# A change to a kernel

A Trainium2 kernel in Tile. Each change is traced through the code before it is run; then its result is given, and at the end why.

## The inputs

From the reference program:

~~~python
kernel_name = 'mk_adaln_attn_ffn_d2_seqx_r4_0cb072'
~~~

The reference program's inputs, by name, type and shape:

~~~text
x: float32 [8, 512, 256]
condB_tauraws: float32 [8]
cond_256: float32 [8, 64]
condB_bn2: float32 [8]
cond_1024: float32 [8, 256]
itok_B_0_7: int32 [8]
itok_B_0_6: int32 [8]
L0_cond_tau_ctx: float32 []
L0_cond_Wg: float32 [256, 512]
L0_cond_bg: float32 [256]
L0_cond_Wn1: float32 [64, 256]
L0_cond_bn1: float32 [64]
L0_cond_Wsoma: float32 [256, 256]
L0_cond_bsoma: float32 [256]
L0_cond_Wtemp: float32 [256, 256]
L0_cond_btemp: float32 [256]
L0_cond_Wout: float32 [256, 256]
L0_cond_gamma: float32 [256]
L0_cond_beta: float32 [256]
L0_attn_W_in: float32 [1024, 256]
L0_attn_conv_w: float32 [512, 1, 4]
L0_attn_conv_b: float32 [512]
L0_attn_W_x: float32 [96, 512]
L0_attn_W_dt: float32 [512, 64]
L0_attn_b_dt: float32 [512]
L0_attn_A_raw: float32 [16, 512]
L0_attn_D: float32 [512]
L0_attn_W_out: float32 [256, 512]
L0_cond2_weight: float32 [8, 256, 256]
L0_cond2_bias: float32 [8, 256]
L0_ffn_Wg: float32 [256, 8]
L0_ffn_bg: float32 [8]
L0_ffn_W1: float32 [8, 256, 512]
L0_ffn_b1: float32 [8, 512]
L0_ffn_W2: float32 [8, 512, 256]
L0_ffn_b2: float32 [8, 256]
L1_cond_wi: float32 [1024, 256]
L1_cond_wo: float32 [256, 1024]
L1_cond_common_wi_a: float32 [16, 256]
L1_cond_common_wi_b: float32 [1024, 16]
L1_cond_common_wo_a: float32 [16, 1024]
L1_cond_common_wo_b: float32 [256, 16]
L1_cond_experts_wi_a: float32 [8, 16, 256]
L1_cond_experts_wi_b: float32 [8, 1024, 16]
L1_cond_experts_wo_a: float32 [8, 16, 1024]
L1_cond_experts_wo_b: float32 [8, 256, 16]
L1_attn_Wq: float32 [512, 256]
L1_attn_Wk: float32 [512, 256]
L1_attn_Wv: float32 [2048, 256]
L1_cond2_down_w: float32 [8, 256, 128]
L1_cond2_down_b: float32 [8, 128]
L1_cond2_up_w: float32 [8, 128, 256]
L1_cond2_up_b: float32 [8, 256]
L1_cond2_ln_g: float32 [8, 256]
L1_cond2_ln_b: float32 [8, 256]
L1_ffn_Wg: float32 [256, 32]
L1_ffn_W1: float32 [32, 256, 128]
L1_ffn_W2: float32 [32, 128, 256]
L1_ffn_W3: float32 [32, 256, 128]
L1_ffn_Ws1: float32 [256, 256]
L1_ffn_Ws2: float32 [256, 256]
L1_ffn_Ws3: float32 [256, 256]
~~~

## The kernel

This version passes the check below. Parts that the changes do not touch are left out, as marked.

~~~python
from contextlib import ExitStack, nullcontext
import numpy as np
import concourse.bass as bass
import concourse.tile as tile
from concourse import mybir
from concourse.masks import make_identity
from concourse._compat import with_exitstack
F32 = mybir.dt.float32
I32 = mybir.dt.int32
AF = mybir.ActivationFunctionType
ALU = mybir.AluOpType
AX = mybir.AxisListType
PSUM = bass.MemoryType.PSUM
P = 128
NB = 8
T = 512
C = 256
KC = C // P
EPS = 1e-5
U32 = mybir.dt.uint32
BF16 = mybir.dt.bfloat16
TS = 256
FAR = float(1 << 20)
E2, K2 = 8, 2
E4, K4, CAP4 = 32, 4, 2048
RW2, RW4 = C + 2 * K2, C + 2 * K4
# ... lines 27 to 33 stand in the diff
    ("tau", 9), ("bn2c", 1), ("fbg", 8), ("bg", 2), ("bsoma", 2), ("btemp", 2), ("gamma", 2),
    ("beta", 2), ("bn1", 1), ("convw", 16), ("convb", 4), ("bdt", 4), ("D", 4), ("A", 64),
    ("blend", 16),
):
    _COLS[_name] = (_n, _n + _w)
    _n += _w
NCOLS = _n
@with_exitstack
def adaln_attn_ffn_kernel(ctx: ExitStack, tc: tile.TileContext, d: dict, out: bass.AP):
    nc = tc.nc
    ts = bass.ts
    const = ctx.enter_context(tc.tile_pool(name="const", bufs=1))
    ident = const.tile([P, P], F32, tag="ident", name="ident")
    make_identity(nc, ident)
    onesdiv = const.tile([P, P], F32, tag="onesdiv", name="onesdiv")
    nc.vector.memset(onesdiv, 1.0 / C)
    one = const.tile([P, 1], F32, tag="one", name="one")
    nc.vector.memset(one, 1.0)
    epst = const.tile([P, 1], F32, tag="epst", name="epst")
    nc.vector.memset(epst, EPS)
    ids = const.tile([1, 2 * NB], I32, tag="ids", name="ids")
    nc.sync.dma_start(ids[:, 0:NB], d["id7"])
    nc.sync.dma_start(ids[:, NB : 2 * NB], d["id6"])
    cols = const.tile([P, NCOLS], F32, tag="cols", name="cols")
    nc.sync.dma_start(cols, d["cols"])
    def col(name, i=0, n=1, p=P):
        a = _COLS[name][0] + i
        return cols[:p, a : a + n]
    def mm(o, pairs):
        for i, (lhsT, rhs) in enumerate(pairs):
            nc.tensor.matmul(o, lhsT, rhs, start=(i == 0), stop=(i == len(pairs) - 1))
    def rep(a, n):
        return a[:, None, :].to_broadcast([a.shape[0], n, a.shape[1]])
    def dynamic(b, which):
        return nc.sync.value_load(ids[0:1, which * NB + b : which * NB + b + 1], min_val=0, max_val=7)
    def layernorm(pool, ps_tile, o, bufs=1):
        mean = ps_tile()
        mm(mean, [(onesdiv, o[:, k, :]) for k in range(KC)])
        cen = pool.tile([P, KC, T], F32, tag="ln_c", name="ln_c", bufs=bufs)
        nc.vector.tensor_tensor(cen, o, rep(mean, KC), ALU.subtract)
        yield 1
        sq = pool.tile([P, KC, T], F32, tag="ln_q", name="ln_q", bufs=bufs)
        nc.gpsimd.tensor_tensor(sq, cen, cen, ALU.mult)
        var = ps_tile()
        mm(var, [(onesdiv, sq[:, k, :]) for k in range(KC)])
        rstd = pool.tile([P, T], F32, tag="ln_r", name="ln_r", bufs=bufs)
        nc.scalar.activation(rstd, var, AF.Sqrt, bias=epst)
        nc.vector.reciprocal(rstd, rstd)
        return cen, rstd
    def softmax(pool, lg, E, scale):
        mx = pool.tile([P, 4], F32, tag="sm_m", name="sm_m")
        nc.vector.tensor_reduce(mx, lg, AX.X, ALU.max)
        pr = pool.tile([P, 4, E], F32, tag="sm_p", name="sm_p")
        nc.vector.tensor_tensor(pr, lg, mx[:, :, None].to_broadcast([P, 4, E]), ALU.subtract)
        nc.scalar.activation(pr, pr, AF.Exp, scale=scale)
        sm = pool.tile([P, 4], F32, tag="sm_s", name="sm_s")
        nc.vector.tensor_reduce(sm, pr, AX.X, ALU.add)
        nc.vector.reciprocal(sm, sm)
        nc.vector.tensor_tensor(pr, pr, sm[:, :, None].to_broadcast([P, 4, E]), ALU.mult)
        return pr
    dram = ctx.enter_context(tc.tile_pool(name="dram", bufs=1, space=bass.MemoryType.DRAM))
# ... lines 95 to 103 left out
    nc.vector.tensor_scalar(later, iota_t, iota_p, -1.0, ALU.is_lt, ALU.mult)
    zeros = dram.tile([P, 16 * (C + 8)], F32, name="zeros", tag="zeros")
    fills = []
    def table(name, n, w, zero=True):
# ... lines 108 to 111 left out
        for i in range(n // (16 * P)):
            fills.append((v[i], zeros[:, 0 : 16 * w]))
        return t
    def last_of(engine):
        return next(i for i in reversed(nc.cur_bb.bb.instructions) if i.engine == engine)
    def filling(pieces):
        first = E2 * len(GROUPS[0]) * T // (16 * P)
        z = const.tile([P, 132], F32, tag="z", name="z")
        nc.vector.memset(z, 0.0)
        nc.sync.dma_start(zeros.rearrange("p (r f) -> p r f", f=132), z[:, None, :].to_broadcast([P, 32, 132]))
        for n, c in enumerate(pieces):
            if fills and n % 4 == 1 and (n > 44 or n < 4 * first):
# ... lines 124 to 129 stand in the diff
            out=table_, out_offset=bass.IndirectOffsetOnAxis(ap=idx, axis=0), in_=src, in_offset=None,
            bounds_check=n - 1, oob_is_err=False,
        )
        if group in members:
            tc.declare_no_dep(i.ins, group=group, reason="unique rows")
# ... lines 135 to 140 stand in the diff
            tc.add_manual_dep(f.ins, m.name, SYNC)
        return f.ins
    def load_after(f, to, src):
        i = nc.sync.dma_start(to, src).ins
        tc.add_manual_dep(i, f.name, SYNC)
        return i
    def behind(ins):
        return tc.issue_after(ins) if ins is not None else nullcontext()
    def interleave(gens, skew):
        gens, active, step = iter(gens), [], 0
        while True:
            g = next(gens, None) if step % skew == 0 else None
            if g is not None:
# ... lines 154 to 156 left out
            for g in list(active):
                c = next(g, None)
                if c is None:
# ... lines 160 to 163 left out
    def Counts(pool, E):
        t = pool.tile([P, NB + 1, E], F32, tag="counts", name="counts")
        nc.vector.memset(t[:, 0, :], 0.0)
        return t
    def dispatch(b, c, ti, dest0, counts, pool, ps_tile, ps_turn, E, K, cap, tab, group):
# ... lines 169 to 178 left out
        with nc.allow_low_precision("zeros and ones"):
            nc.vector.tensor_reduce(sel, oh.rearrange("p a k e -> p a e k"), AX.X, ALU.add)
        for h in range(2):
            pt = ps_turn()
            for a in range(2):
                for k in range(KC):
                    nc.tensor.transpose(pt[:, C * a + P * k : C * a + P * (k + 1)], c[:, k, ts(2 * h + a, P)], ident)
            nc.any.tensor_copy(row[:, 2 * h : 2 * h + 2, 0:C], pt.rearrange("p (a c) -> p a c", a=2))
        yield 2
        pt = ps_tile()
# ... lines 189 to 196 left out
        nc.vector.tensor_tensor(oh, oh, pos[:, :, None, :].to_broadcast([P, 4, K, E]), ALU.mult)
        pk = pool.tile([P, 4, K], F32, tag="pk", name="pk")
        nc.vector.tensor_reduce(pk, oh, AX.X, ALU.add)
        sl = pool.tile([P, 4, K], F32, tag="sl", name="sl")
        nc.vector.tensor_scalar(sl, pk, float(cap), FAR, ALU.is_gt, ALU.mult)
# ... lines 202 to 208 left out
    def schedule(total, pool, ps_tile, E, cap, NT):
# ... lines 210 to 214 left out
        nc.vector.tensor_scalar(edge, iota_e[:, 0 : cap // TS], float(TS), None, ALU.mult)
        nc.vector.tensor_tensor(
            ge, n[:, :, None].to_broadcast([P, E, cap // TS]), edge[:, None, :].to_broadcast([P, E, cap // TS]), ALU.is_gt)
        nc.vector.tensor_reduce(nt, ge, AX.X, ALU.add)
        end = pool.tile([P, E], F32, tag="sc_e", name="sc_e")
        nc.vector.tensor_tensor_scan(end, one.to_broadcast([P, E]), nt, 0.0, ALU.mult, ALU.add)
        start = pool.tile([P, E], F32, tag="sc_s", name="sc_s")
        nc.vector.tensor_tensor(start, end, nt, ALU.subtract)
        te = pool.tile([P, 2], F32, tag="sc_te", name="sc_te")
        nc.vector.tensor_scalar(end, end, iota_p, None, ALU.is_le)
        nc.vector.tensor_reduce(te[:, 0:1], end, AX.X, ALU.add)
        nc.vector.scalar_tensor_tensor(start, start, iota_p, start, ALU.is_le, ALU.mult)
        nc.vector.tensor_reduce(te[:, 1:2], start, AX.X, ALU.max)
        nc.vector.tensor_tensor(te[:, 1:2], iota_p, te[:, 1:2], ALU.subtract)
        nc.vector.scalar_tensor_tensor(te[:, 1:2], te[:, 0:1], float(cap // TS), te[:, 1:2], ALU.mult, ALU.add)
        nc.vector.tensor_scalar(te[:, 1:2], te[:, 1:2], float(E * cap // TS - 1), None, ALU.min)
        dg = pool.tile([P, P], F32, tag="sc_dg", name="sc_dg")
        nc.vector.tensor_scalar(dg, ident, te[:, 0:1], float(C), ALU.mult, ALU.mult)
        pt = ps_tile()
        mm(pt[:, 0:NT], [(onesdiv, dg[:, 0:NT])])
# ... lines 235 to 237 left out
        mm(pr[0:1, 0:NT], [(te[:, 1:2], ident[:, 0:NT])])
        rows = pool.tile([1, 2 * NT], I32, tag="sc_row", name="sc_row")
        nc.vector.tensor_scalar(rows[:, 0:NT], teb[0:1, :], float(E - 1), None, ALU.min)
        nc.vector.tensor_copy(rows[:, NT : 2 * NT], pr[0:1, 0:NT])
        return rows, teb
    def tokens_in(pool, ps_tile, xt, bufs=3):
        pt = ps_tile()
        for k in range(KC):
            for j in range(2):
                nc.tensor.transpose(pt[:, TS * k + P * j : TS * k + P * (j + 1)], xt[:, j, ts(k, P)], ident)
        xT = pool.tile([P, KC, TS], F32, tag="xT", name="xT", bufs=bufs)
        nc.scalar.copy(xT.rearrange("p k t -> p (k t)"), pt)
        return xT
    def tokens_out(pool, xt, ys, te, K, tok, n, group):
        m = pool.tile([P, 2, K], F32, tag="to_m", name="to_m", bufs=3)
        nc.vector.scalar_tensor_tensor(m, xt[:, :, C : C + K], te, xt[:, :, C + K : C + 2 * K], ALU.is_equal, ALU.mult)
        dst = pool.tile([P, 2], F32, tag="to_d", name="to_d", bufs=3)
        nc.vector.tensor_reduce(dst, m, AX.X, ALU.add)
# ... lines 256 to 259 left out
    def gather(r, b, pool, yts, wts, K, tok, f, tags=(("tg", 2), ("tacc", 2))):
        tokv = tok.rearrange("(t p k) c -> t p k c", p=P, k=K)
        for a in range(4):
            g = pool.tile([P, K, C], F32, tag=tags[0][0], name="tg", bufs=tags[0][1])
            load_after(f, g, tokv[4 * r + a])
            acc = pool.tile([P, C], F32, tag=tags[1][0], name="tacc", bufs=tags[1][1])
            nc.scalar.activation(acc, g[:, 0, :], AF.Identity, scale=wts[:, b, a, 0:1])
            for k in range(1, K):
                nc.vector.scalar_tensor_tensor(acc, g[:, k, :], wts[:, b, a, k : k + 1], acc, ALU.mult, ALU.add)
            for k in range(KC):
                nc.tensor.transpose(yts[k][:, ts(a, P)], acc[:, ts(k, P)], ident)
        return yts
    def split3(pool, src, outs, p0, p1):
# ... lines 273 to 281 stand in the diff
    wts4 = const.tile([P, NB, 4, K4], F32, tag="wts4", name="wts4")
    three = const.tile([96, 32], BF16, tag="three", name="three")
    nc.vector.tensor_tensor(three, ident[0:96, 0:32], ident[0:96, 32:64], ALU.add)
    nc.vector.tensor_tensor(three, three, ident[0:96, 64:96], ALU.add)
    def dests(K):
        t = const.tile([P, 4, K], F32, tag=f"dest{K}", name="dest")
        nc.gpsimd.iota(t, pattern=[[P * K, 4], [1, K]], base=-(1 << 20), channel_multiplier=K,
                       allow_small_or_imprecise_dtypes=True)
        return t
    dest2, dest4 = dests(K2), dests(K4)
    xa = [dram.tile([P, KC, T], F32, name=f"xa{b}", tag=f"xa{b}") for b in range(NB)]
    xb = [dram.tile([P, KC, T], F32, name=f"xb{b}", tag=f"xb{b}") for b in range(NB)]
    tab2, tok2 = [], []
    def tables():
        for q, bs in enumerate(GROUPS):
            tab2.append(table(f"tab2_{q}", E2 * len(bs) * T, RW2))
            tok2.append(table(f"tok2_{q}", len(bs) * T * K2, C, zero=False))
        return table("tab4", E4 * CAP4, RW4), table("tok4", NB * T * K4, C)
    done = set()
    def thread_x(wp, wk, ps):
# ... lines 302 to 305 left out
        def gx():
            return ps.tile([P, T], F32, tag="gx", name="gx", bufs=2)
        rows = {}
        def get_row(b):
            t = wk.tile([P, KC, T], F32, tag="x", name="x")
            nc.sync.dma_start(t, d["x"][b])
            rows[b] = t
        get_row(0)
        Wn1 = load("Wn1", [P, KC, 64])
        Wn2 = load("Wn2", [64, 8])
        Wg = load("Wg", [P, 2 * KC, C])
        Wsoma = load("Wsoma", [P, KC, C])
        Wtemp = load("Wtemp", [P, KC, C])
        Wout = load("Wout", [P, KC, C])
        W_in = load("W_in", [P, KC, 1024])
        W_x = load("W_x", [P, 4, 96])
        W_dt = load("W_dt", [64, 512])
        W_out = load("W_out", [P, 4, C])
        alpha = wp.tile([P, 9], F32, tag="alpha", name="alpha")
        nc.scalar.activation(alpha, col("tau", 0, 9), AF.Sigmoid, scale=-1.0)
        A = wp.tile([P, 16, 4], F32, tag="Aexp", name="Aexp")
        nc.scalar.activation(A, col("A", 0, 64).rearrange("p (j n) -> p j n", j=16), AF.Exp)
        nc.vector.tensor_scalar(A, A, -1.0, None, ALU.mult)
        blend = wp.tile([P, KC, 8], F32, tag="blend", name="blend")
        bm = wp.tile([P, KC], F32, tag="bm", name="bm")
        nc.vector.tensor_reduce(bm, col("blend", 0, 16).rearrange("p (k e) -> p k e", k=KC), AX.X, ALU.max)
        nc.vector.tensor_tensor(
            blend, col("blend", 0, 16).rearrange("p (k e) -> p k e", k=KC),
            bm[:, :, None].to_broadcast([P, KC, 8]), ALU.subtract,
        )
        nc.scalar.activation(blend, blend, AF.Exp)
        nc.vector.tensor_reduce(bm, blend, AX.X, ALU.add)
        nc.vector.reciprocal(bm, bm)
        nc.vector.tensor_tensor(blend, blend, bm[:, :, None].to_broadcast([P, KC, 8]), ALU.mult)
        wb = wp.tile([P, 8], F32, tag="wb", name="wb")
        cb = wp.tile([P, 4], F32, tag="cb", name="cb")
        def prepare():
            for k in range(KC):
                nc.vector.tensor_reduce(bm[:, k : k + 1], Wout[:, k, :], AX.X, ALU.add)
                nc.vector.tensor_scalar(bm[:, k : k + 1], bm[:, k : k + 1], 1.0 / C, None, ALU.mult)
                nc.vector.tensor_scalar(Wout[:, k, :], Wout[:, k, :], bm[:, k : k + 1], None, ALU.subtract)
            pt = gx()
            for j in range(8):
                mm(pt[:, j : j + 1], [(W_in[:, k, ts(j, P)], col("beta", k)) for k in range(KC)])
            nc.vector.tensor_copy(wb, pt[:, 0:8])
            for k in range(KC):
                nc.vector.tensor_scalar(W_in[:, k, :], W_in[:, k, :], col("gamma", k), None, ALU.mult)
            for j in range(4):
                nc.vector.scalar_tensor_tensor(
                    cb[:, j : j + 1], wb[:, j : j + 1], col("convw", 4 * j + 3), col("convb", j), ALU.mult, ALU.add)
        xps = []
        for i in range(2):
            t = wp.tile([P, T + 3], F32, tag=f"xp{i}", name=f"xp{i}")
            nc.gpsimd.memset(t[:, 0:3], 0.0)
# ... lines 360 to 399 stand in the diff
                        tr, alpha[:, 1 + i : 2 + i].to_broadcast([P, T]), gm[:, k, :], 0.0, ALU.mult, ALU.add)
                    if i == 0:
                        nc.vector.tensor_scalar(temporal[:, k, :], tr, blend[:, k, 0:1], None, ALU.mult)
# ... lines 403 to 496 stand in the diff
        def states(g):
            return quads[:, g].rearrange("k n c -> k (n c)")
        packs = [dram.tile([4, P, 2, T], F32, name=f"pack{i}", tag=f"pack{i}") for i in range(2)]
        xzs = [dram.tile([P, 4, 2, T], F32, name=f"xzs{i}", tag=f"xzs{i}") for i in range(2)]
        got, B4s = {}, {}
        def get_pack(b, j, k):
            t = wk.tile([P, 2, T], F32, tag="pack", name="packed", bufs=5)
            src = packs[b % 2][j, 32 * k : 32 * k + 32]
            nc.sync.dma_start(t, src[None].to_broadcast([4, 32, 2, T]))
            got[b, j, k] = t
        def get_B4(b, g):
            pt = gx()
            mm(pt, [(states(g), rows[b])])
            t = wk.tile([P, T], F32, tag="B4", name="B4", bufs=4)
            nc.scalar.copy(t, pt)
            B4s[b, g] = t
        fold = wp.tile([P, 32], F32, tag="fold", name="fold")
# ... lines 514 to 607 stand in the diff
        cap = n * T
        def g():
            return ps.tile([P, T], F32, tag="g", name="g", bufs=2)
        def acc():
            return ps.tile([P, T], F32, tag="acc", name="acc", bufs=2)
        with ExitStack() as ph:
            wp = ph.enter_context(tc.tile_pool(name=f"w2_{q}", bufs=1))
            pr2 = ph.enter_context(ExitStack())
            wk = pr2.enter_context(tc.tile_pool(name=f"r2_{q}", bufs=2))
            FC = 4
            fWg = wp.tile([P, KC, E2], F32, tag="fWg", name="fWg")
            nc.sync.dma_start(fWg, d["fWg"])
            counts = Counts(wp, E2)
            def route(r, b):
                x = wk.tile([P, KC, T], F32, tag="x2", name="x2")
                nc.sync.dma_start(x, xa[b])
# ... lines 624 to 626 left out
                cb = wk.tile([P, KC], F32, tag="cb", name="cb")
                nc.sync.dma_start(cb, d["c2b"][bass.ds(s, 1)].rearrange("s p k -> p (s k)"))
                c2 = wk.tile([P, KC, T], F32, tag="c2", name="c2")
                for e in range(KC):
                    pt = g()
                    mm(pt, [(cw[:, k, ts(e, P)], x[:, k, :]) for k in range(KC)])
                    nc.vector.tensor_scalar(c2[:, e, :], pt, cb[:, e : e + 1], None, ALU.add)
# ... lines 634 to 636 left out
                for a in range(4):
                    mm(lp[:, a, :], [(c2[:, k, ts(a, P)], fWg[:, k, :]) for k in range(KC)])
                lg = wk.tile([P, 4, E2], F32, tag="lg", name="lg")
                nc.vector.tensor_tensor(lg, lp, rep(col("fbg", 0, 8), 4), ALU.add)
# ... lines 641 to 651 left out
                nc.vector.tensor_tensor(wts2[:, b], top[:, :, 0:K2], sm[:, :, None].to_broadcast([P, 4, K2]), ALU.mult)
                for _ in dispatch(r, c2, ti, dest2, counts, wk, g, acc, E2, K2, cap, tab, f"tab2_{q}"):
                    yield 4
                yield 4
            for r, b in enumerate(bs):
                yield from route(r, b)
# ... lines 658 to 660 left out
            wk = ph.enter_context(tc.tile_pool(name=f"k2_{q}", bufs=2))
            NT = (n * T * K2 + E2 * (TS - 1)) // TS
            tiles, teb = schedule(counts[:, n, :], wp, g, E2, cap, NT)
            yield 10
            last = []
# ... lines 666 to 699 left out
        with ExitStack() as ph:
            wk = ph.enter_context(tc.tile_pool(name=f"k3_{q}", bufs=1))
            H = 8
# ... lines 703 to 804 left out
    def top4(wp, wk, ps):
# ... lines 806 to 811 left out
        def ps_tile():
            return ps.tile([P, T], F32, tag="gx", name="g4", bufs=2)
        xs = []
        counts = Counts(wp, E4)
        def route(b):
            x = wp.tile([P, KC, T], F32, tag=f"x{b}", name=f"x{b}")
            nc.sync.dma_start(x, xb[b])
            xs.append(x)
# ... lines 820 to 827 left out
            mm(pt, [(dw[:, k, :], x[:, k, :]) for k in range(KC)])
            z = wk.tile([P, T], F32, tag="z", name="z")
            nc.scalar.activation(z, pt, AF.Relu, bias=av[:, 0:1])
            yield 1
            y = wk.tile([P, KC, T], F32, tag="y", name="y4")
            for e in range(KC):
                pt = ps_tile()
                mm(pt, [(uw[:, ts(e, P)], z)])
                nc.vector.scalar_tensor_tensor(y[:, e, :], pt, av[:, 1 + e : 2 + e], x[:, e, :], ALU.add, ALU.add)
            yield 1
            c, rstd = yield from layernorm(wk, ps_tile, y, bufs=2)
            yield 1
            for k in range(KC):
                nc.vector.scalar_tensor_tensor(c[:, k, :], c[:, k, :], av[:, 3 + k : 4 + k], rstd, ALU.mult, ALU.mult)
# ... lines 842 to 845 left out
            for a in range(4):
                mm(lp[:, a, :], [(c[:, k, ts(a, P)], gW[:, k, :]) for k in range(KC)])
# ... lines 848 to 854 left out
            yield from dispatch(b, c, ti, dest4, counts, wk, ps_tile, ps_tile, E4, K4, CAP4, tab4, "tab4")
            yield 1
            yp = [ps.tile([P, T], F32, tag=t, name="y4p") for t in ("yp", "c4")]
            for f in range(KC):
                pa = ps_tile()
                mm(pa, [(sh["Ws1"][:, k, ts(f, P)], c[:, k, :]) for k in range(KC)])
                pb = ps_tile()
                mm(pb, [(sh["Ws3"][:, k, ts(f, P)], c[:, k, :]) for k in range(KC)])
                a = wk.tile([P, T], F32, tag="a", name="a4", bufs=2)
                nc.scalar.activation(a, pa, AF.Silu)
                nc.vector.tensor_tensor(a, a, pb, ALU.mult)
                for k in range(KC):
                    nc.tensor.matmul(yp[k], sh["Ws2"][:, f, ts(k, P)], a, start=(f == 0), stop=(f == KC - 1))
                yield 1
            for k in range(KC):
                nc.vector.tensor_tensor(x[:, k, :], x[:, k, :], yp[k], ALU.add)
        return route, xs, counts
    with ExitStack() as ph:
        pps = ph.enter_context(ExitStack())
        psx = pps.enter_context(tc.tile_pool(name="psx", bufs=1, space=PSUM))
# ... lines 875 to 882 stand in the diff
            while not done.issuperset(bs):
                next(X, 0)
            then = GROUPS[q + 1]
            nx = ny = 0.0
            for c in thread_y(q, bs, psy):
                ny += c
                while not done.issuperset(then) and nx / (len(then) * XROW) < ny / span(bs):
                    nx += next(X, 0)
        for _ in X:
            pass
        assert not fills
        px.close()
        wp = ph.enter_context(tc.tile_pool(name="w4", bufs=1))
        pr4 = ph.enter_context(ExitStack())
        route, xs, counts = top4(wp, pr4.enter_context(tc.tile_pool(name="k4", bufs=2)), psx)
        bs = GROUPS[-1]
        R = interleave((route(b) for b in range(NB - 1)), 5)
        nx = ny = 0.0
        for c in thread_y(len(GROUPS) - 1, bs, psy):
            ny += c
            while nx is not None and nx / ((NB - 1) * P4ROW) < ny / span(bs):
                c = next(R, None)
                nx = None if c is None else nx + c
        for _ in R:
            pass
        for _ in route(NB - 1):
# ... lines 909 to 912 left out
        wk = ph.enter_context(tc.tile_pool(name="t4", bufs=2))
        ps = ph.enter_context(tc.tile_pool(name="ps4", bufs=1, space=PSUM))
        def ps_tile():
            return ps.tile([P, T], F32, tag="g", name="g4", bufs=8)
        NT = (NB * T * K4 + E4 * (TS - 1)) // TS
        rows, teb = schedule(counts[:, NB, :], wp, ps_tile, E4, CAP4, NT)
        last = []
        tab4v = tab4.rearrange("(v p j) f -> v p (j f)", p=P, j=2)
        def expert_tile(i):
            with behind(last[-5] if i > 4 else None):
                te = nc.sync.value_load(rows[0:1, i : i + 1], min_val=0, max_val=E4 - 1)
                v = nc.sync.value_load(rows[0:1, NT + i : NT + i + 1], min_val=0, max_val=E4 * CAP4 // TS - 1)
# ... lines 925 to 927 left out
                last.append(load_after(
# ... lines 929 to 933 left out
            for j in range(2):
                mm(pab[:, ts(j, TS)], [(w[:, TS * j + P * k : TS * j + P * (k + 1)], xT[:, k, :]) for k in range(KC)])
            a = wk.tile([P, TS], F32, tag="ea", name="ea", bufs=3)
            nc.scalar.activation(a, pab[:, 0:TS], AF.Silu)
            nc.vector.tensor_tensor(a, a, pab[:, TS : 2 * TS], ALU.mult)
            yield 1
            py = ps_tile()
            for j in range(2):
                mm(py[:, ts(j, C)], [(a[:, ts(j, P)], w[:, 512:768])])
# ... lines 943 to 945 left out
        for _ in interleave((expert_tile(i) for i in range(NT)), 1):
# ... lines 947 to 962 left out
def _layouts(i):
# ... lines 964 to 967 left out
    rows = lambda v: np.broadcast_to(np.asarray(v).reshape(1, -1), (P, np.asarray(v).size))
    bn1 = np.zeros((P, 1), np.float32)
# ... lines 970 to 1043 left out
~~~

## The check

Each version is built for the chip and then run in the instruction-level simulator with its race detector on. The run must end, and the outputs must be finite and agree with the reference within bounds. A version can fail by a data race, a semaphore race, a deadlock, NaN or inf, wrong values, a read of memory that it has not written, or a refusal by the build. The simulator fills memory that was never written with NaN and refuses most reads of bytes that still belong to an earlier tile. Tile gives a tile its slot at its first write; tiles of one tag take their slots in the order in which the code first writes them, while other ready work may be reordered; a deadlock over slots is found when the kernel is built.

## Change 1, to the kernel above

~~~diff
--- before.py
+++ after.py
@@ -27,7 +27,7 @@
 FW = 1024 + 1024 + C + 4
 GROUPS = [[0], [1, 2], [3, 4, 5], [6, 7]]
 NEX = 4
-XROW, YROW, YGROUP, YTILE, P4ROW = 269.0, 242.0, 20.0, 9.0, 10.0
+XROW, YROW, YGROUP, YTILE, P4ROW = 256.0, 242.0, 20.0, 9.0, 10.0
 _COLS = {}
 _n = 0
 for _name, _w in (
@@ -124,6 +124,18 @@
                 to, src = fills.pop(0)
                 tc.add_manual_dep(nc.sync.dma_start(to, src).ins, last_of(mybir.EngineType.DVE).name, SYNC)
             yield c
+    def in_order(X):
+        last = {}
+        while True:
+            n = len(nc.cur_bb.bb.instructions)
+            c = next(X, None)
+            for i in nc.cur_bb.bb.instructions[n:]:
+                if i.engine in last:
+                    tc.add_manual_dep(i, last[i.engine].name, NOSYNC)
+                last[i.engine] = i
+            if c is None:
+                return
+            yield c
     members = {}
     def scatter(table_, idx, src, n, group):
         i = nc.gpsimd.indirect_dma_start(
@@ -135,6 +147,12 @@
         tc.add_to_no_dep_group(group, i.ins)
         members.setdefault(group, []).append(i.ins)
     SYNC = mybir.DependencyInfo(mybir.DependencyClass.Sync, mybir.DependencyReason.DATA)
+    NOSYNC = mybir.DependencyInfo(mybir.DependencyClass.NoSync, mybir.DependencyReason.DATA)
+    def follow(i, before):
+        tc.add_manual_dep(i.ins, before.name, NOSYNC)
+    def chain(matmuls):
+        for a, b in zip(matmuls, matmuls[1:]):
+            follow(b, a.ins)
     def fence(group):
         f = nc.gpsimd.memset(const.tile([1, 8], F32, tag=f"fence_{group}", name="fence"), 0.0)
         for m in members[group]:
@@ -273,9 +291,13 @@
         r = pool.tile([P, T], F32, tag="tr", name="s3_r", bufs=2)[p0:p1, :]
         m = pool.tile([P, T], BF16, tag="s3_m", name="s3_m")[p0:p1, :]
         nc.scalar.copy(outs[0], src)
+        yield
         nc.vector.tensor_tensor(r, src, outs[0], ALU.subtract)
+        yield
         nc.scalar.copy(m, r)
+        yield
         nc.gpsimd.tensor_tensor(r, r, m, ALU.subtract)
+        yield
         nc.scalar.copy(outs[1], m)
         nc.scalar.copy(outs[2], r)
     wts2 = const.tile([P, NB, 4, K2], F32, tag="wts2", name="wts2")
@@ -360,40 +382,67 @@
             xps.append(t)
         m3 = wp.tile([72, T], BF16, tag="m3", name="m3")
         nc.gpsimd.memset(m3, 0.0)
-        def head_a(b):
+        def head(b):
             x = rows[b]
-            pt = gx()
-            mm(pt[:64, :], [(Wn1[:, k, :], x[:, k, :]) for k in range(KC)])
+            p0 = gx()
+            mm(p0[:64, :], [(Wn1[:, k, :], x[:, k, :]) for k in range(KC)])
+            yield
             h1 = wk.tile([64, T], F32, tag="sg", name="h1", bufs=2)
-            nc.scalar.activation(h1, pt[:64, :], AF.Gelu, bias=col("bn1", p=64))
-            yield 3
-            pt = gx()
-            mm(pt[:8, :], [(Wn2, h1)])
-            m8 = wk.tile([8, T], F32, tag="tr", name="m8", bufs=2)
-            nc.scalar.activation(m8, pt[:8, :], AF.Sigmoid, bias=col("bn2c", p=8))
-            split3(wk, m8, [m3[0:8, :], m3[32:40, :], m3[64:72, :]], 0, 8)
-            yield 4
+            nc.scalar.activation(h1, p0[:64, :], AF.Gelu, bias=col("bn1", p=64))
+            yield
+            p0 = gx()
+            mm(p0[:8, :], [(Wn2, h1)])
+            yield
+            m8 = wk.tile([8, T], F32, tag="dt", name="m8")
+            nc.scalar.activation(m8, p0[:8, :], AF.Sigmoid, bias=col("bn2c", p=8))
+            split = split3(wk, m8, [m3[0:8, :], m3[32:40, :], m3[64:72, :]], 0, 8)
+            next(split)
             ct = wk.tile([P, KC, T], F32, tag="ct", name="ct")
-            for k in range(KC):
+            def context(k):
                 nc.vector.tensor_tensor_scan(
                     ct[:, k, :], alpha[:, 0:1].to_broadcast([P, T]), x[:, k, :], 0.0, ALU.mult, ALU.add)
-                yield 1.3
-            gated = wk.tile([P, KC, T], F32, tag="gated", name="gated")
-            for e in range(KC):
+            context(0)
+            yield
+            next(split)
+            context(1)
+            yield
+            next(split)
+            def gate(e):
                 pt = gx()
                 mm(pt, [(Wg[:, k, ts(e, P)], x[:, k, :]) for k in range(KC)]
                    + [(Wg[:, KC + k, ts(e, P)], ct[:, k, :]) for k in range(KC)])
+                return pt
+            def sigmoid(pt, e, name):
                 sg = wk.tile([P, T], F32, tag="sg", name="sg", bufs=2)
-                nc.scalar.activation(sg, pt, AF.Sigmoid, bias=col("bg", e))
-                nc.gpsimd.tensor_tensor(gated[:, e, :], x[:, e, :], sg, ALU.mult)
-            yield 4
-            temporal = wk.tile([P, KC, T], F32, tag="ct", name="temporal")
-            for i in range(8):
+                nc.scalar.activation(sg, pt, AF.Sigmoid, bias=col(name, e))
+                return sg
+            gated = wk.tile([P, KC, T], F32, tag="gated", name="gated")
+            p0 = gate(0)
+            yield
+            next(split)
+            s0 = sigmoid(p0, 0, "bg")
+            p1 = gate(1)
+            yield
+            next(split, None)
+            nc.gpsimd.tensor_tensor(gated[:, 0, :], x[:, 0, :], s0, ALU.mult)
+            s1 = sigmoid(p1, 1, "bg")
+            yield
+            nc.gpsimd.tensor_tensor(gated[:, 1, :], x[:, 1, :], s1, ALU.mult)
+            def modulation(i):
                 pt = gx()
                 mm(pt, [(three[0:72, i : i + 1].to_broadcast([72, P]), m3)])
+                return pt
+            p0 = modulation(0)
+            yield
+            temporal = wk.tile([P, KC, T], F32, tag="ct", name="temporal")
+            soma = wk.tile([P, KC, T], F32, tag="xc", name="soma")
+            for i in range(8):
                 gm = wk.tile([P, KC, T], F32, tag="gm", name="gm")
-                nc.vector.scalar_tensor_tensor(gm, rep(pt, KC), 0.5, gated, ALU.add, ALU.mult)
-                yield 1.5
+                nc.vector.scalar_tensor_tensor(gm, rep(p0, KC), 0.5, gated, ALU.add, ALU.mult)
+                if i in (3, 4):
+                    p0 = gx()
+                    mm(p0, [(Wsoma[:, c, ts(i - 3, P)], x[:, c, :]) for c in range(KC)])
+                yield
                 for k in range(KC):
                     tr = wk.tile([P, T], F32, tag="tr", name="tr", bufs=2)
                     nc.vector.tensor_tensor_scan(
@@ -403,94 +452,151 @@
                     else:
                         nc.vector.scalar_tensor_tensor(
                             temporal[:, k, :], tr, blend[:, k, i : i + 1], temporal[:, k, :], ALU.mult, ALU.add)
-                    yield 2.2
-            soma = wk.tile([P, KC, T], F32, tag="gm", name="soma")
-            for e in range(KC):
+                    if k == 0 and i in (3, 4):
+                        nc.scalar.activation(soma[:, i - 3, :], p0, AF.Gelu, bias=col("bsoma", i - 3))
+                    if k == 1 and i < 7:
+                        p0 = modulation(i + 1)
+                    if k == 1 and i == 5 and b + 1 < NB:
+                        get_row(b + 1)
+                    yield
+            def project(W, a, e):
                 pt = gx()
-                mm(pt, [(Wsoma[:, k, ts(e, P)], x[:, k, :]) for k in range(KC)])
-                nc.scalar.activation(soma[:, e, :], pt, AF.Gelu, bias=col("bsoma", e))
-            yield 3
-            for e in range(KC):
-                pt = gx()
-                mm(pt, [(Wtemp[:, k, ts(e, P)], temporal[:, k, :]) for k in range(KC)])
-                sg = wk.tile([P, T], F32, tag="sg", name="sg", bufs=2)
-                nc.scalar.activation(sg, pt, AF.Sigmoid, bias=col("btemp", e))
-                nc.gpsimd.tensor_tensor(soma[:, e, :], soma[:, e, :], sg, ALU.mult)
-            yield 3
+                mm(pt, [(W[:, k, ts(e, P)], a[:, k, :]) for k in range(KC)])
+                return pt
+            p0 = project(Wtemp, temporal, 0)
+            yield
+            s0 = sigmoid(p0, 0, "btemp")
+            p1 = project(Wtemp, temporal, 1)
+            yield
+            nc.gpsimd.tensor_tensor(soma[:, 0, :], soma[:, 0, :], s0, ALU.mult)
+            s1 = sigmoid(p1, 1, "btemp")
+            yield
+            nc.gpsimd.tensor_tensor(soma[:, 1, :], soma[:, 1, :], s1, ALU.mult)
+            yield
             cen = wk.tile([P, KC, T], F32, tag="cen", name="cen")
             sq = wk.tile([P, KC, T], F32, tag="gated", name="sq")
-            for e in range(KC):
-                pt = gx()
-                mm(pt, [(Wout[:, k, ts(e, P)], soma[:, k, :]) for k in range(KC)])
-                nc.scalar.copy(cen[:, e, :], pt)
-                nc.scalar.activation(sq[:, e, :], pt, AF.Square)
-                yield 2
-            pt = gx()
-            mm(pt, [(onesdiv, sq[:, k, :]) for k in range(KC)])
+            p0 = project(Wout, soma, 0)
+            yield
+            nc.scalar.copy(cen[:, 0, :], p0)
+            nc.scalar.activation(sq[:, 0, :], p0, AF.Square)
+            p1 = project(Wout, soma, 1)
+            yield
+            nc.scalar.copy(cen[:, 1, :], p1)
+            nc.scalar.activation(sq[:, 1, :], p1, AF.Square)
+            yield
+            p0 = gx()
+            mm(p0, [(onesdiv, sq[:, k, :]) for k in range(KC)])
+            yield
             rstd = wk.tile([P, T], F32, tag="sg", name="rstd", bufs=2)
-            nc.scalar.activation(rstd, pt, AF.Ln, bias=epst)
+            nc.scalar.activation(rstd, p0, AF.Ln, bias=epst)
             nc.scalar.activation(rstd, rstd, AF.Exp, scale=-0.5)
+            yield
             nc.vector.tensor_tensor(cen, cen, rep(rstd, KC), ALU.mult)
-            yield 3
-            rows[b] = cen
-            if b + 1 < NB:
-                get_row(b + 1)
-        def head_b(b):
-            cn = rows[b]
+            yield
             xc = wk.tile([P, 4, T], F32, tag="xc", name="xc")
-            for j in range(4):
-                pt = gx()
-                mm(pt, [(W_in[:, k, ts(j, P)], cn[:, k, :]) for k in range(KC)])
-                xp = xps[j % 2]
-                nc.scalar.activation(xp[:, 3:], pt, AF.Identity, bias=wb[:, j : j + 1])
-                cv = xc[:, j, :]
-                nc.scalar.activation(cv, pt, AF.Identity, scale=col("convw", 4 * j + 3), bias=cb[:, j : j + 1])
+            def taps(pt, j):
+                nc.scalar.activation(xps[j % 2][:, 3:], pt, AF.Identity, bias=wb[:, j : j + 1])
+                nc.scalar.activation(
+                    xc[:, j, :], pt, AF.Identity, scale=col("convw", 4 * j + 3), bias=cb[:, j : j + 1])
+            def conv(j):
                 for i in range(3):
                     nc.vector.scalar_tensor_tensor(
-                        cv, xp[:, i : i + T], col("convw", 4 * j + i), cv, ALU.mult, ALU.add)
-                yield 3
-            nc.scalar.activation(xc, xc, AF.Silu)
-            nc.sync.dma_start(xzs[b % 2][:, :, 0, :], xc)
-            for j in range(4):
-                pt = gx()
-                mm(pt, [(W_in[:, k, ts(4 + j, P)], cn[:, k, :]) for k in range(KC)])
+                        xc[:, j, :], xps[j % 2][:, i : i + T], col("convw", 4 * j + i), xc[:, j, :], ALU.mult, ALU.add)
+            def silu_z(pt, j):
                 sz = wk.tile([P, T], F32, tag="sg", name="sz", bufs=2)
                 nc.scalar.activation(sz, pt, AF.Silu, bias=wb[:, 4 + j : 5 + j])
                 nc.sync.dma_start(xzs[b % 2][:, j, 1, :], sz)
-            yield 5
-            pt = gx()
-            mm(pt[:96, :], [(W_x[:, j, :], xc[:, j, :]) for j in range(4)])
+            pj = [project(W_in, cen, 0)]
+            yield
+            for j in range(4):
+                if j > 0:
+                    conv(j - 1)
+                taps(pj[j], j)
+                pj.append(project(W_in, cen, j + 1))
+                yield
+            conv(3)
+            silu_z(pj[4], 0)
+            pj.append(project(W_in, cen, 5))
+            yield
+            silu_z(pj[5], 1)
+            nc.scalar.activation(xc, xc, AF.Silu)
+            nc.sync.dma_start(xzs[b % 2][:, :, 0, :], xc)
+            pj.append(project(W_in, cen, 6))
+            yield
+            silu_z(pj[6], 2)
+            pj.append(project(W_in, cen, 7))
+            yield
+            silu_z(pj[7], 3)
+            p0 = gx()
+            mm(p0[:96, :], [(W_x[:, j, :], xc[:, j, :]) for j in range(4)])
+            yield
             dt = wk.tile([64, T], F32, tag="dt", name="dt")
-            nc.scalar.copy(dt, pt[:64, :])
+            nc.scalar.copy(dt, p0[:64, :])
             bc3 = wk.tile([96, T], BF16, tag="bc3", name="bc3", bufs=2)
-            split3(wk, pt[64:96, :], [bc3[64:96, :], bc3[32:64, :], bc3[0:32, :]], 64, 96)
-            yield 3
-            for j2 in range(2):
-                dds, es = [], []
-                for j in (2 * j2, 2 * j2 + 1):
-                    pt = gx()
-                    mm(pt, [(W_dt[:, ts(j, P)], dt)])
-                    dd = wk.tile([P, 2, T], F32, tag=("gated", "ct")[j % 2], name="dd")
-                    e = wk.tile([P, T], F32, tag="sg", name="sp_e", bufs=2)
-                    nc.scalar.activation(e, pt, AF.Abs, bias=col("bdt", j))
-                    nc.vector.tensor_scalar(dd[:, 0, :], pt, col("bdt", j), 0.0, ALU.add, ALU.max)
-                    nc.scalar.activation(e, e, AF.Exp, scale=-1.0)
-                    u = dd[:, 1, :]
-                    nc.vector.tensor_scalar(u, e, 1.0, None, ALU.add)
-                    nc.vector.scalar_tensor_tensor(e, u, 1.0, e, ALU.subtract, ALU.subtract)
-                    dds.append(dd)
-                    es.append(e)
-                yield 3
-                for dd in dds:
-                    nc.scalar.activation(dd[:, 1, :], dd[:, 1, :], AF.Ln)
-                for j, dd, e in zip((2 * j2, 2 * j2 + 1), dds, es):
-                    u = dd[:, 1, :]
-                    nc.gpsimd.tensor_tensor(u, u, e, ALU.subtract)
-                    nc.gpsimd.tensor_tensor(dd[:, 0, :], dd[:, 0, :], u, ALU.add)
-                    nc.gpsimd.tensor_tensor(dd[:, 1, :], dd[:, 0, :], xc[:, j, :], ALU.mult)
-                    nc.sync.dma_start(packs[b % 2][j], dd)
-                yield 3
+            split = split3(wk, p0[64:96, :], [bc3[64:96, :], bc3[32:64, :], bc3[0:32, :]], 64, 96)
+            next(split)
+            yield
+            next(split)
+            dds, es, pd = {}, {}, {}
+            def delta(j):
+                pd[j] = gx()
+                mm(pd[j], [(W_dt[:, ts(j, P)], dt)])
+            def soft1(j):
+                dd = dds[j] = wk.tile([P, 2, T], F32, tag=("gated", "ct")[j % 2], name="dd")
+                e = es[j] = wk.tile([P, T], F32, tag="sg", name="sp_e", bufs=2)
+                nc.scalar.activation(e, pd[j], AF.Abs, bias=col("bdt", j))
+                nc.vector.tensor_scalar(dd[:, 0, :], pd[j], col("bdt", j), 0.0, ALU.add, ALU.max)
+                nc.scalar.activation(e, e, AF.Exp, scale=-1.0)
+            def soft2(j):
+                u, e = dds[j][:, 1, :], es[j]
+                nc.vector.tensor_scalar(u, e, 1.0, None, ALU.add)
+                nc.vector.scalar_tensor_tensor(e, u, 1.0, e, ALU.subtract, ALU.subtract)
+            def soft3(j):
+                nc.scalar.activation(dds[j][:, 1, :], dds[j][:, 1, :], AF.Ln)
+            def soft4(j):
+                dd = dds[j]
+                u = dd[:, 1, :]
+                nc.gpsimd.tensor_tensor(u, u, es[j], ALU.subtract)
+                nc.gpsimd.tensor_tensor(dd[:, 0, :], dd[:, 0, :], u, ALU.add)
+                nc.gpsimd.tensor_tensor(dd[:, 1, :], dd[:, 0, :], xc[:, j, :], ALU.mult)
+                nc.sync.dma_start(packs[b % 2][j], dd)
+            delta(0)
+            yield
+            next(split)
+            soft1(0)
+            delta(1)
+            yield
+            next(split)
+            soft2(0)
+            soft1(1)
+            yield
+            next(split, None)
+            soft2(1)
+            soft3(0)
+            soft3(1)
             rows[b] = bc3
+            yield
+            soft4(0)
+            ready.add(b)
+            yield
+            soft4(1)
+            yield
+            delta(2)
+            yield
+            soft1(2)
+            delta(3)
+            yield
+            soft2(2)
+            soft1(3)
+            yield
+            soft2(3)
+            soft3(2)
+            soft3(3)
+            yield
+            soft4(2)
+            yield
+            soft4(3)
+            yield
         quads = wp.tile([96, 8, 4, 32], BF16, tag="quads", name="quads")
         nc.vector.tensor_copy(
             quads, three.rearrange("k (g n) -> k g n", g=8)[:, :, :, None].to_broadcast([96, 8, 4, 32]))
@@ -514,94 +620,111 @@
         nc.vector.tensor_tensor(fold, ident[:, 0:32], ident[:, 32:64], ALU.add)
         nc.vector.tensor_tensor(fold, fold, ident[:, 64:96], ALU.add)
         nc.vector.tensor_tensor(fold, fold, ident[:, 96:128], ALU.add)
-        def scan(b):
-            bc3 = rows[b]
-            items = [(j, g, k) for j in range(4) for g in range(4) for k in range(4)]
-            yps, Cs, hs, dAs, xz = {}, {}, {}, {}, {}
-            y8 = wk.tile([P, 4, T], F32, tag="y8", name="y8")
-            def begin(i):
-                j, g, k = items[i]
-                t = got[b, j, k]
-                dA = wk.tile([P, T], F32, tag="dA", name="dA", bufs=4)
-                nc.scalar.activation(dA, t[:, 0, :], AF.Exp, scale=A[:, 4 * j + k, g : g + 1])
-                h = wk.tile([P, T], F32, tag="h", name="h", bufs=8)
-                nc.gpsimd.tensor_tensor(h, t[:, 1, :], B4s[b, g], ALU.mult)
-                hs[i], dAs[i] = h, dA
-                if (g, k) == (1, 0):
-                    xz[j] = wk.tile([P, 2, T], F32, tag="xz", name="xz")
-                    nc.sync.dma_start(xz[j], xzs[b % 2][:, j])
-                if j == 0 and g < 3 and k == 1:
-                    get_B4(b, g + 1)
-                if j < 3 and (g, k) == (2, 3):
-                    get_pack(b, j + 1, 0)
-                if j < 3 and g == 3 and k < 3:
-                    get_pack(b, j + 1, k + 1)
-                if j == 3 and b + 1 < NB and g == 3:
-                    if k == 0:
-                        get_pack(b + 1, 0, 0)
-                    if k < 3:
-                        get_pack(b + 1, 0, k + 1)
-                    if k == 3:
-                        get_B4(b + 1, 0)
-            def run(i):
-                j, g, k = items[i]
-                h = hs[i]
+        ready = set()
+        due, product = {}, []
+        items = [(b, j, g, k) for b in range(NB) for j in range(4) for g in range(4) for k in range(4)]
+        yps, Cs, hs, dAs, xz, y8s = {}, {}, {}, {}, {}, {}
+        def begin(n):
+            b, j, g, k = items[n]
+            t = got[b, j, k]
+            dA = wk.tile([P, T], F32, tag="dA", name="dA", bufs=4)
+            nc.scalar.activation(dA, t[:, 0, :], AF.Exp, scale=A[:, 4 * j + k, g : g + 1])
+            h = wk.tile([P, T], F32, tag="h", name="h", bufs=8)
+            nc.gpsimd.tensor_tensor(h, t[:, 1, :], B4s[b, g], ALU.mult)
+            hs[n], dAs[n] = h, dA
+            if (g, k) == (1, 3):
+                xz[b, j] = wk.tile([P, 2, T], F32, tag="xz", name="xz")
+                nc.sync.dma_start(xz[b, j], xzs[b % 2][:, j])
+            if j == 0 and g < 3 and k == 1:
+                get_B4(b, g + 1)
+            if j < 3 and (g, k) == (2, 3):
+                get_pack(b, j + 1, 0)
+            if j < 3 and g == 3 and k < 3:
+                get_pack(b, j + 1, k + 1)
+            if j == 3 and b + 1 < NB and g == 3:
                 if k == 0:
-                    Cs[0] = ps.tile([P, T], F32, tag="c4", name="c4")
-                    mm(Cs[0], [(states(4 + g), bc3)])
-                nc.vector.tensor_tensor_scan(h, dAs.pop(i), h, 0.0, ALU.mult, ALU.add)
-                nc.vector.tensor_tensor(h, h, Cs[0], ALU.mult)
-            def add(i):
-                j, g, k = items[i]
-                if g == 0:
-                    yps[j] = ps.tile([P, T], F32, tag="yp", name="yp")
-                for k in range(4):
-                    nc.tensor.matmul(
-                        yps[j][32 * k : 32 * k + 32, :], fold, hs.pop(i + k), start=(g == 0), stop=(g == 3))
-                if g == 3:
-                    y = wk.tile([P, T], F32, tag="tr", name="y", bufs=2)
-                    nc.vector.scalar_tensor_tensor(y, xz[j][:, 0, :], col("D", j), yps.pop(j), ALU.mult, ALU.add)
-                    nc.gpsimd.tensor_tensor(y8[:, j, :], xz.pop(j)[:, 1, :], y, ALU.mult)
-            begin(0)
-            begin(1)
-            for i in range(64):
-                if i == 58:
-                    yield from after[0]
-                if i < 62:
-                    begin(i + 2)
-                run(i)
-                if i % 4 == 0 and i > 0:
-                    add(i - 4)
-                if i % 2:
-                    yield 5
-            add(60)
-            x = wk.tile([P, KC, T], F32, tag="gm", name="xr")
-            nc.sync.dma_start(x, d["x"][b])
-            for e in range(KC):
-                pt = gx()
-                mm(pt, [(W_out[:, j, ts(e, P)], y8[:, j, :]) for j in range(4)])
+                    get_pack(b + 1, 0, 0)
+                if k < 3:
+                    get_pack(b + 1, 0, k + 1)
+                if k == 3:
+                    get_B4(b + 1, 0)
+        def run(n):
+            b, j, g, k = items[n]
+            h = hs[n]
+            if k == 0:
+                Cs[0] = ps.tile([P, T], F32, tag="c4", name="c4")
+                mm(Cs[0], [(states(4 + g), rows[b])])
+            nc.vector.tensor_tensor_scan(h, dAs.pop(n), h, 0.0, ALU.mult, ALU.add)
+            product[:] = [nc.vector.tensor_tensor(h, h, Cs[0], ALU.mult).ins]
+            if k == 3:
+                due.setdefault(n + 1, []).append(lambda: add(n - 3))
+        def add(n):
+            b, j, g, _ = items[n]
+            if g == 0:
+                yps[0] = ps.tile([P, T], F32, tag="yp", name="yp")
+            chain([nc.tensor.matmul(
+                yps[0][32 * k : 32 * k + 32, :], fold, hs.pop(n + k), start=(g == 0), stop=(g == 3)) for k in range(4)])
+            if g == 3:
+                if j == 0:
+                    y8s[b] = wk.tile([P, 4, T], F32, tag="y8", name="y8")
+                due.setdefault(n + 5, []).append(lambda: gate(b, j, n + 6))
+        def gate(b, j, n):
+            y = wk.tile([P, T], F32, tag="tr", name="y", bufs=2)
+            nc.vector.scalar_tensor_tensor(y, xz[b, j][:, 0, :], col("D", j), yps.pop(0), ALU.mult, ALU.add)
+            due.setdefault(n, []).append(lambda: nc.gpsimd.tensor_tensor(
+                y8s[b][:, j, :], xz.pop((b, j))[:, 1, :], y, ALU.mult))
+            if j == 3:
+                due.setdefault(n + 2, []).append(lambda: finish(b, 0, n + 2))
+        def finish(b, e, n, x=None):
+            if e == 0:
+                x = wk.tile([P, KC, T], F32, tag="cen", name="xr")
+                nc.sync.dma_start(x, d["x"][b])
+            pt = gx()
+            mm(pt, [(W_out[:, j, ts(e, P)], y8s[b][:, j, :]) for j in range(4)])
+            def sum_():
                 nc.vector.tensor_tensor(x[:, e, :], x[:, e, :], pt, ALU.add)
-            nc.sync.dma_start(xa[b], x)
+                if e == 0:
+                    finish(b, 1, n + 1, x)
+                else:
+                    nc.sync.dma_start(xa[b], x)
+                    done.add(b)
+            due.setdefault(n + 1, []).append(sum_)
+        def pieces():
+            for b in range(NB):
+                for i, _ in enumerate(head(b)):
+                    if b == 0 and i == 14:
+                        prepare()
+                    yield
+        H = pieces()
+        while 0 not in ready:
+            next(H)
             yield 3
-        after = [None]
-        for i, c in enumerate(head_a(0)):
-            if i == 14:
-                prepare()
-            yield c
-        yield from head_b(0)
         for k in range(4):
             get_pack(0, 0, k)
         get_B4(0, 0)
-        def head(b):
-            yield from head_a(b)
-            yield from head_b(b)
-        for b in range(NB):
-            after[0] = head(b + 1) if b + 1 < NB else iter(())
-            for c in scan(b):
-                c += next(after[0], 0)
-                c += next(after[0], 0)
-                yield c
-            done.add(b)
+        begin(0)
+        begin(1)
+        N = len(items)
+        for n in range(N):
+            b, i = divmod(n, 64)
+            if i == 58 and b + 1 < NB:
+                while b + 1 not in ready:
+                    next(H)
+                    yield 0
+            if n + 2 < N:
+                begin(n + 2)
+            run(n)
+            for f in due.pop(n, ()):
+                f()
+            next(H, None)
+            if i % 12 == 4:
+                next(H, None)
+            yield 4
+        while due:
+            n = min(due)
+            for f in due.pop(n):
+                f()
+            yield 4
     def thread_y(q, bs, ps):
         n = len(bs)
         tab, tok = tab2[q], tok2[q]
@@ -875,8 +998,8 @@
         psy = pps.enter_context(tc.tile_pool(name="psy", bufs=1, space=PSUM))
         px = ph.enter_context(ExitStack())
         tab4, tok4 = tables()
-        X = filling(thread_x(
-            px.enter_context(tc.tile_pool(name="wx", bufs=1)), px.enter_context(tc.tile_pool(name="kx", bufs=1)), psx))
+        X = filling(in_order(thread_x(
+            px.enter_context(tc.tile_pool(name="wx", bufs=1)), px.enter_context(tc.tile_pool(name="kx", bufs=1)), psx)))
         def span(bs):
             return len(bs) * YROW + YGROUP + (len(bs) * T * K2 + E2 * (TS - 1)) // TS * YTILE
         for q, bs in enumerate(GROUPS[:-1]):
~~~

### Trace

1. The diff, in order.
- `XROW` goes from 269 to 256, a pacing constant.
- `in_order` wraps `thread_x` and adds a NoSync edge between successive instructions of one engine. `NOSYNC`, `follow` and `chain` are new.
- `split3` becomes a generator with four yields (tags `tr`, `s3_m`).
- `head_a` and `head_b` merge into a finely cut `head`. `m8` moves to tag `dt`, `soma` to `xc`, and `get_row(b+1)` moves to `i == 5`.
- `scan` becomes global `begin/run/add/gate/finish` with a `due` table. `xr` moves from `gm` to `cen`, and the `xz` load goes from item (1,0) to (1,3).
- The driver advances `H`, and `X` is wrapped by `in_order`.

2. Do the `split3` stages all run? A generator with four yields needs five `next` calls. The m8 split gets one after `m8`, one before `context(1)`, one before `gate(0)`, one before `s0`, and `next(split, None)`. The last writes `m3[32:40]` and `m3[64:72]` before `modulation(0)`. The second split gets one after `dt`, one before `delta(0)`, one before `soft1(0)`, one before `soft2(0)`, and `next(split, None)` before `rows[b] = bc3`. All outputs are written before their first read, and operands and partitions are as before.

3. How many pieces does `head` have? 9 yields up to `modulation(0)`, 24 in the loop (33), 43 after the `cen` multiply, 44 after `project(W_in, cen, 0)`, 48 after the taps, 52 after W_x, 58 at `ready.add(b)`, 65 at the end. A block of 64 items advances H by 64 plus 5 (`i % 12 == 4` at 4, 16, 28, 40, 52), so 69. H therefore drifts ahead of the scan.

4. H positions. The prologue stops at 58. By block 0, i=57, 63 more give 121, so head 1 stands at 56; the `while` loop adds 2, giving 123. Block 1 starts at 129. Later starts are 198, 267, 336, 405, 474, with heads beginning at multiples of 65. So block 2 starts with head 3 at 3, block 4 with head 5 at 11, block 6 with head 7 at 19. At i=57 of block 5 the position is 468, head 7 at 13. Head b+2 never gets far while block b runs.

5. Can that lead overwrite `packs`, `xzs` or `bc3`? Head b+2 writes `xzs[b % 2]` at 49 to 52, `bc3` (bufs=2) at 53 and `packs[b % 2]` from 58. It stands at most near 19 when block b ends. `get_pack(b+1,0,0)` is called from `begin(60)` at i=58, after the `ready` loop, and `soft4(0)` comes before `ready.add`. `soft4(1)` follows in the next piece, long before `get_pack(b+1,1,0)` at i=9 of the next block. Closed.

6. `rows`: `get_row(b+1)` sets `rows[b+1]` to an x tile. Head b+1 takes it at its start and later replaces it by `bc3` at piece 57. `get_B4(b+1,0)` comes from `begin(63)` at i=61, when it holds `bc3`. The single `x` slot is last read by Wsoma at i=4, and refilled at i=5. Closed.

7. Tag `cen` now has one slot for `cen` and `xr`. Suspicion: `xr` requested while head's `cen` is live would deadlock, since chained engines cannot step aside. `add(60)` runs at next-block i=0, `gate` at i=1, the product at i=2, `finish` e=0 at i=4, e=1 at i=5, the store at i=6. Head is then at most near 19+8=27 (block 6), while `cen` is first written after piece 38. In block 7 heads are exhausted. The previous head's `cen` is last read by W_in 7, about piece 51. Closed by the count.

8. PSUM `gx`, two slots: is a third ever needed? Head holds one tile at each yield; each step reads it before asking for another, including Wsoma at i=3,4 (`gm` reads `p0` first) and `p0[64:96]`, whose subtract comes before `delta(0)`. `finish` holds one from i=4 to i=6. `get_B4` is called at i=61 and, for `begin(1)`, `begin(5)`, `begin(9)`, at i=63, 3, 7. It never meets the `finish` tile. `prepare()` at enumerate index 14 falls after loop i=1, k=1, with only `modulation(2)` held, so two. Closed.

9. Other slots.
- `tr` (2): split's `r` plus `y` held one step is two; the temporal `tr` is used within its step, outside both splits.
- `sg` (2): `es[0]` and `es[1]`, both consumed by `soft4` before `soft1(2)`.
- `dt`: `m8` is finished at the subtract, and `dt` at `delta(3)`.
- `xc`: `soma` ends at Wout e=1, before `taps(0)`; the previous `xc` ended at `soft4(3)`.
- `ct` and `gated`: `dd` 0 and 1 are stored before `dd` 2 and 3.

10. Scan slots. `h`: at `begin(n+2)` with k=0, items n-4 to n+2 are live, 7 of 8. `dA`: 3 of 4. `pack`: four plus one at (2,3); at (3,0) of j=3 one is consumed first, then two are fetched, 5 of 5. `xz`: the product for j ends at relative step 2 of the next j, while the new load is called at step 5. `yp`: `gate` reads it at n0+5, the next group starts at n0+8. `y8` of block b-1 is last read at i=5, rewritten at i=18. All fit.

11. Conv: `taps(2)` rewrites `xps[0]` after `conv(0)` was emitted at j=1, and the Silu over `xc` follows `conv(3)`. The softplus formula is unchanged.

12. `due`: are entries ever missed? Each key is later than the step adding it: n+1, n+5, n+6, n+8, n+9, n+10. The tail drains `min(due)` until empty and marks row 7 in `done`. Closures bind parameters, not loop variables; head's local `gate(e)` shadows only inside `head`.

13. `assert not fills`: tables need 16 pieces for tab2 (2 per row), 32 for tab4, 8 for tok4, 56 in all (assuming the left-out lines of `table` skip only on `zero=False`). Fills at n=1 and 5, then 45, 49, ... up to 257. X yields over 570 pieces. The 16 tab2 pieces finish near n=97, before row 0 is done near 128, so no zeroing follows a scatter.

14. `in_order` edges run backward in program order only, and X needs nothing from thread_y, so they close no cycle given steps 7 to 10. NoSync edges add order; the question is whether one could displace a tracked Sync edge, such as `rstd` Ln then Exp on ScalarE, or the scan then multiply on VectorE. The Trainium skill's VectorE page says a same-engine read-after-write without a semaphore can be stale. The lines treat the manual edge as an addition, and `issue_after` already adds the same kind; no printed line of `thread_x` removes a tracked dependency. This remains the residual doubt.

15. `add` matmuls: each writes its own 32-partition quadrant, with `start` at g=0. By the Trainium skill's PSUM page the clearing is per bank and quadrant, so the groups do not clear each other.

16. Weighing: no fault found. The riskiest new access is `xr` in the single `cen` slot, closed by `finish` at i=4 to 6 with head below piece 38. The forecast is a pass, with the doubt in step 14.

Verdict before the run: it passes the check (chance of passing: 85 in 100).

### Result

The version passed the check.

## Why change 1 passed

A near version deadlocked:

~~~text
DeadlockException: Deadlock detected!
Tile h_9032 (needed by I-9033, InstTensorTensor from kernel.py::633) is waiting for a slot of tag 'h' (without tag= or offset=, a tile's tag is its name) of pool 'kx' (bufs=8); all of that tag's slots are held by h_8809, h_8822, h_8872, h_8890, h_8901, h_8945, h_8975, h_9004.
Tile gx_8963 (needed by I-8964, InstMatmult from kernel.py::64) is waiting for a slot of tag 'gx' (without tag= or offset=, a tile's tag is its name) of pool 'psx' (bufs=2); all of that tag's slots are held by gx_8911, gx_8955.
If the tiles on a line above must be live at the same time, raise bufs= for their tag or give some of them another tag.
[cut]
~~~

From that version to this one (the hunks that bear on the fault; 2 others are left out):

~~~diff
--- before.py
+++ after.py
@@ -437,12 +437,10 @@
             temporal = wk.tile([P, KC, T], F32, tag="ct", name="temporal")
             soma = wk.tile([P, KC, T], F32, tag="xc", name="soma")
-            ps_ = {}
             for i in range(8):
                 gm = wk.tile([P, KC, T], F32, tag="gm", name="gm")
                 nc.vector.scalar_tensor_tensor(gm, rep(p0, KC), 0.5, gated, ALU.add, ALU.mult)
-                if i in (4, 5):
-                    nc.scalar.activation(soma[:, i - 4, :], ps_.pop(i - 4), AF.Gelu, bias=col("bsoma", i - 4))
-                if i < 7:
-                    p0 = modulation(i + 1)
+                if i in (3, 4):
+                    p0 = gx()
+                    mm(p0, [(Wsoma[:, c, ts(i - 3, P)], x[:, c, :]) for c in range(KC)])
                 yield
                 for k in range(KC):
@@ -456,6 +454,7 @@
                             temporal[:, k, :], tr, blend[:, k, i : i + 1], temporal[:, k, :], ALU.mult, ALU.add)
                     if k == 0 and i in (3, 4):
-                        pt = ps_[i - 3] = gx()
-                        mm(pt, [(Wsoma[:, c, ts(i - 3, P)], x[:, c, :]) for c in range(KC)])
+                        nc.scalar.activation(soma[:, i - 3, :], p0, AF.Gelu, bias=col("bsoma", i - 3))
+                    if k == 1 and i < 7:
+                        p0 = modulation(i + 1)
                     if k == 1 and i == 5 and b + 1 < NB:
                         get_row(b + 1)
@@ -526,4 +525,7 @@
             yield
             silu_z(pj[6], 2)
+            pj.append(project(W_in, cen, 7))
+            yield
+            silu_z(pj[7], 3)
             p0 = gx()
             mm(p0[:96, :], [(W_x[:, j, :], xc[:, j, :]) for j in range(4)])
@@ -534,8 +536,6 @@
             split = split3(wk, p0[64:96, :], [bc3[64:96, :], bc3[32:64, :], bc3[0:32, :]], 64, 96)
             next(split)
-            pj.append(project(W_in, cen, 7))
             yield
             next(split)
-            silu_z(pj[7], 3)
             dds, es, pd = {}, {}, {}
             def delta(j):
@@ -581,9 +581,9 @@
             yield
             soft4(1)
+            yield
             delta(2)
             yield
+            soft1(2)
             delta(3)
-            yield
-            soft1(2)
             yield
             soft2(2)
~~~

The tightest place is tag `gx`, two slots, shared by `head`, `get_B4` and `finish`. `in_order` chains each engine's instructions, so `thread_x`'s TensorE work behind a third request cannot pass it, and a later-ordered reader that depends on such work, directly or through its own engine's chain, cannot free a slot. The near version's message shows both `gx` slots held by gx_8911 and gx_8955, with I-8964 waiting and `h` full behind it.

In that version `head` kept two tiles across a `yield` in three places: the Wsoma tile in `ps_` beside `p0 = modulation(i + 1)`; `pj[7]` beside the W_x `p0` that `split3` still had to read; and `delta(2)` beside `delta(3)`. A scan tile live beside these two makes three. The message does not say which place or caller it was, so the pairing is only likely.

This version keeps at most one `head` tile at each `yield`. `gm` reads `p0` before Wsoma takes a tile, and Gelu reads that before `p0 = modulation(i + 1)`. `silu_z(pj[7], 3)` precedes the W_x request, and `soft1(2)` precedes `delta(3)`. `finish` holds one tile from i=4 to i=6 and `get_B4` asks at i=61, 63, 3 and 7, so the total stays at two. The deciding rule, two slots and no reordering past the chain, comes from the code and the message.

On a chip. No chip run of this version is shown, and a pass in the simulator leaves that open.

The trace in hindsight. The forecast was right. Step 8 decided it: at most one `head` tile at each yield, and `get_B4` never meeting the `finish` tile. Recounting gives the same 65 pieces per head, 69 advances per block, seven of eight `h` slots and 56 fills. Step 13 rested on an assumption about left-out lines of `table`. Step 14 left open whether a NoSync edge could displace a tracked dependency; the pass settles that for the simulator's race detector only. Step 16 named the single `cen` slot as the riskiest access; the near version's message points to `gx` instead, which step 8 had already closed.

To carry over. When interleaved streams share a small PSUM tag and a change pins each engine to program order, count the tiles each stream still holds at every `yield`, and add the other stream's requests at that step.
